# A change to a kernel

A Trainium2 kernel in raw Bass. Each change is traced through the code before it is run; then its result is given, and at the end why.

## The inputs

From the reference program:

~~~python
kernel_name = 'mk_flamingo_gated_d4_seqx_r4_754fd3'
~~~

The reference program's inputs, by name, type and shape:

~~~text
x: float32 [2, 1024, 256]
ctx_1024: float32 [2, 77, 256]
fside_BxSxS2_0: float32 [2, 1024, 77]
mask_Bx1xSxS2_ff0: float32 [2, 1, 1024, 77]
mask_Bx1x1xS2_ff0: float32 [2, 1, 1, 77]
mask_Bx1xSxS2_ik1: int32 [2, 1, 1024, 77]
g_xattn: float32 [4]
g_ffn: float32 [4]
L0_xattn_wq: float32 [256, 16, 64]
L0_xattn_wk: float32 [256, 16, 64]
L0_xattn_wv: float32 [256, 16, 64]
L0_xattn_wo: float32 [16, 64, 256]
L0_ffn_qweights: int32 [6, 256, 256]
L0_ffn_scales: float32 [6, 256, 16]
L0_ffn_biases: float32 [6, 256]
L0_ffn_lora_a: float32 [6, 32, 256]
L0_ffn_lora_b: float32 [6, 256, 32]
L0_ffn_ln_gamma: float32 [3, 256]
L0_ffn_ln_beta: float32 [3, 256]
L1_xattn_Wq: float32 [4, 256, 16, 64]
L1_xattn_Wk: float32 [4, 256, 16, 64]
L1_xattn_Wv: float32 [4, 256, 16, 64]
L1_xattn_Wo: float32 [4, 16, 64, 256]
L1_xattn_Wth: float32 [4, 1, 32]
L1_xattn_bth: float32 [4, 32]
L1_xattn_Wto: float32 [4, 32, 1]
L1_xattn_bto: float32 [4, 1]
L1_xattn_Wf1: float32 [4, 256, 1024]
L1_xattn_bf1: float32 [4, 1024]
L1_xattn_Wf2: float32 [4, 1024, 256]
L1_xattn_bf2: float32 [4, 256]
L1_ffn_gate_w: float32 [8, 256]
L1_ffn_gate_b: float32 [8]
L1_ffn_rms_w: float32 [8]
L1_ffn_w1: float32 [8, 256, 512]
L1_ffn_b1: float32 [8, 512]
L1_ffn_w2: float32 [8, 512, 256]
L1_ffn_b2: float32 [8, 256]
L2_xattn_Wv: float32 [16, 16]
L2_xattn_Wk: float32 [16, 16]
L2_xattn_Wq: float32 [16, 16]
L2_xattn_Wo: float32 [256, 256]
L2_xattn_bo: float32 [256]
L2_ffn_gate_w: float32 [256, 8]
L2_ffn_sh_gate: float32 [256, 512]
L2_ffn_sh_up: float32 [256, 512]
L2_ffn_sh_down: float32 [512, 256]
L2_ffn_rt_gate: float32 [8, 256, 512]
L2_ffn_rt_up: float32 [8, 256, 512]
L2_ffn_rt_down: float32 [8, 512, 256]
L3_xattn_Wq: float32 [256, 256]
L3_xattn_bq: float32 [256]
L3_xattn_Wk: float32 [256, 256]
L3_xattn_bk: float32 [256]
L3_xattn_Wv: float32 [256, 256]
L3_xattn_bv: float32 [256]
L3_xattn_Wo: float32 [256, 256]
L3_xattn_bo: float32 [256]
L3_ffn_g1: float32 [256]
L3_ffn_g2: float32 [256]
L3_ffn_w_down: float32 [256, 128]
L3_ffn_wq: float32 [128, 128]
L3_ffn_wk: float32 [128, 128]
L3_ffn_wv: float32 [128, 128]
L3_ffn_w_up: float32 [128, 256]
L3_ffn_router_w: float32 [256, 8]
L3_ffn_w1: float32 [8, 256, 512]
L3_ffn_w2: float32 [8, 512, 256]
L3_ffn_w3: float32 [8, 256, 512]
~~~

## The kernel

This version passes the check below. Parts that the changes do not touch are left out, as marked.

~~~python
from contextlib import ExitStack
import numpy as np
import concourse.bass as bass
from concourse import mybir
from concourse.alu_op_type import AluOpType as ALU
F32 = mybir.dt.float32
I32 = mybir.dt.int32
BF16 = mybir.dt.bfloat16
ACT = mybir.ActivationFunctionType
AX = mybir.AxisListType
P = 128
B, S, D = 2, 1024, 256
KD = D // P
TB = S // P
NT = B * TB
H, S2 = 16, 77
HK = H * S2
CH = -(-HK // P)
LASTROWS = HK - (CH - 1) * P
HE = H * 64
NTE = HE // P
PAIR = 2 * S2
VPAD = P + PAIR
CTX = B * S2
E, F = 8, 512
FC = F // P
CHUNK = 256
GRP = 512
TG = GRP // P
NG = NT // TG
NEG = -1.0e30
BANK = 512
HD3 = 8
STOP = None
class Queue:
    def __init__(self, eng, sem, step=1):
        self.eng, self.sem, self.step, self.count, self.seen = eng, sem, step, 0, {}
    def wait(self, *marks):
        for mark in marks:
            if mark is None:
                continue
            queue, value = mark
            if self.seen.get(id(queue), 0) < value:
                self.eng.wait_ge(queue.sem, value)
                self.seen[id(queue)] = value
    def mark(self, ins):
        ins.then_inc(self.sem, self.step)
        self.count += self.step
        return (self, self.count)
    def last(self):
        return (self, self.count) if self.count else None
    def __call__(self, build, *after):
        self.wait(self.last(), *after)
        return self.mark(build(self.eng))
class Lane(Queue):
    def __init__(self, sem):
        super().__init__(None, sem, 16)
# ... lines 58 to 60 left out
def build(nc, ctx, a, out):
    def sb(name, shape, dt=F32):
        return ctx.enter_context(nc.sbuf_tensor(name, shape, dt))
    def sem(name):
        return ctx.enter_context(nc.semaphore(name))
    def scratch(name, shape, dt=F32):
        return nc.dram_tensor(name, shape, dt, kind="Internal").ap()
    PE = Queue(nc.tensor, sem("pe_done"))
    V = Queue(nc.vector, sem("vector_done"))
    A = Queue(nc.scalar, sem("scalar_done"))
    G = Queue(nc.gpsimd, sem("gpsimd_done"))
    SP = Queue(nc.sync, sem("sync_unused"))
    dma_lanes = [Lane(sem(f"dma_{n}_landed")) for n in "abcdefghij"]
    dma_a, dma_b, dma_c, dma_d, dma_e, dma_f, *more_lanes = dma_lanes
    gather_lanes = [Lane(sem(f"gather_{n}_landed")) for n in "abcdefgh"]
    dma_lanes += gather_lanes
    lanes = [PE, V, A, G, *dma_lanes]
    def load(lane, dst, src, *after, columns=False):
# ... lines 79 to 84 stand in the diff
                SP.wait(lane.last())
        for q in (PE, V, A, G):
            q.wait(q.last())
        if any(lane.count for lane in gather_lanes):
            for lane in gather_lanes:
                G.wait(lane.last())
            nc.gpsimd.dma_reset(range(gather_lanes[0].sem.num, gather_lanes[-1].sem.num + 1))
        nc.all_engine_barrier()
        for q in lanes:
            if q.count and q is not spare:
                nc.vector.sem_clear(q.sem)
        nc.all_engine_barrier()
        for q in lanes:
            if q is not spare:
                q.count = 0
        for q in (PE, V, A, G, SP):
            q.seen = {}
    x = sb("x", [P, NT, D])
    inner = sb("inner", [P, NT, D])
# ... lines 104 to 107 left out
    prep = sb("prep", [P, 2048 + NTE * B * PAIR + B * (NTE * VPAD + P)])
    shared = sb("shared", [P, 2 * HK + 2 * CH * P])
    prob = shared[:, 0:2 * HK].rearrange("p (n c) -> p n c", n=2)
    probT = shared[:, 2 * HK:].rearrange("p (n c m) -> p n c m", n=2, c=CH)
    xnT = shared[:, 0:KD * NT * P].rearrange("p (k n) -> p k n", k=KD)
    bias = sb("bias", [P, NT, S2])
    ctxT = sb("ctxT", [P, KD, CTX])
    ident = sb("ident", [P, P])
    block = sb("block", [P, 8])
    ones = sb("ones", [P, P])
    small = sb("small", [P, 880])
# ... lines 119 to 121 left out
    gates = sb("gates", [P, NT, E])
    tanh_g = sb("tanh_g", [P, 8])
    xn = sb("xn", [P, 2, D])
    xnTt = sb("xnTt", [P, 2, KD, P])
    qTt = sb("qTt", [P, 2, KD, P])
    row = sb("row", [P, 2, 64])
    psum = ctx.enter_context(nc.psum_tensor("psum", [P, 8, BANK], F32))
    flat = psum[:, :, :].rearrange("p b c -> p (b c)")
# ... lines 130 to 133 left out
    for bt in range(B):
# ... lines 135 to 159 left out
    def collect(src, tile):
        return V(lambda e: e.bn_stats(bn6[:, tile, :], src[:, tile, :]))
    def statistics(src, inside=None, outside=None):
        if id(src) not in collected:
# ... lines 164 to 176 left out
    def normalise(dst, src, t, *after):
        return V(lambda e: e.tensor_scalar(dst, src[:, t, :], meanvar[:, t, 0:1], rstd[:, bass.ds(t, 1)],
                                           ALU.subtract, ALU.mult), *after)
    def turn(src, dst_psum, *after):
        PE.wait(*after)
        for k in range(KD):
            ins = nc.tensor.transpose(dst_psum[:, k * P:(k + 1) * P], src[:, k * P:(k + 1) * P],
                                      ident[:, :])
        return PE.mark(ins)
# ... lines 186 to 206 left out
    def prepare_wide(landed=None):
# ... lines 208 to 212 left out
        for w, scale, dst in ((Wk, 0.125, lambda t, i: kexp[64 * i:64 * i + 64, t, :, S2 * i:S2 * i + S2]),
                                      (Wv, 1.0, lambda t, i: vexp[64 * i:64 * i + 64, :, t * VPAD + P + S2 * i:t * VPAD + P + S2 * i + S2])):
            for t in range(NTE):
                bank, free = ring.take()
                PE.wait(landed, free)
# ... lines 218 to 221 left out
                for i in range(2):
                    src = psum[64 * i:64 * i + 64, bank, 0:CTX].rearrange("p (b c) -> p b c", b=B)
                    r = A(lambda e: e.mul(dst(t, i), src, scale), m)
                ring.give(r)
        for t in range(0, NTE, 2):
            bank, free = ring.take()
            PE.wait(free)
# ... lines 229 to 236 left out
        for t in range(NTE):
            for k in range(KD):
                bank, free = ring.take()
                PE.wait(turned, kv_done, free)
# ... lines 241 to 244 left out
        for bt in range(B):
            for c in range(0, CH, 2):
                bank, free = ring.take()
                PE.wait(free)
# ... lines 249 to 256 left out
    def prepare_narrow(kT_of, vT_of, wo_turned, wo_after, kv_bias, out_bias):
# ... lines 258 to 260 left out
        zeroed = G(lambda e: e.memset(vexp16[:, :, :, :].rearrange("p b g c -> p (b g c)"), 0.0))
        ring = Ring([4, 5, 6, 7])
        for g in range(KD):
            for n, (of, dst) in enumerate(((kT_of, kc), (vT_of, vc))):
                bank, free = ring.take()
                PE.wait(free)
# ... lines 267 to 279 left out
        for bt in range(B):
            for c in range(CH):
                bank, free = ring.take()
                PE.wait(expanded, free, wo_after)
# ... lines 284 to 296 left out
    def attention(stream, pieces, scale, biased, gate, project=None):
# ... lines 298 to 300 left out
        xn_read = [None, None]
# ... lines 302 to 324 left out
        def scores(t, cp):
            par = t % 2
            lhs = xnTt if project is None else qTt
            PE.wait(cp, free_s[par])
# ... lines 329 to 336 left out
        def softmax(t, m):
# ... lines 338 to 342 left out
            src = S_ps
            if biased:
                V(lambda e: e.tensor_tensor(Pb, S_ps, bias[:, t, :].unsqueeze(1).to_broadcast([P, H, S2]),
                                            ALU.add))
                src = Pb
# ... lines 348 to 392 left out
        def residual(t, m):
            o = flat[:, (6 + t % 2) * BANK + D:(6 + t % 2) * BANK + 2 * D]
            free_o[t % 2] = V(lambda e: e.scalar_tensor_tensor(stream[:, t, :], o, gate, stream[:, t, :],
                                                               ALU.mult, ALU.add), m)
            collect(stream, t)
        cp = queries(0, keep_tile(0, turn_tile(0, normal(0))))
        scored = scores(0, cp)
        cp = queries(1, keep_tile(1, turn_tile(1, normal(1))))
        done = None
        for t in range(NT):
# ... lines 403 to 409 left out
            if t + 2 < NT:
                cp = keep_tile(t + 2, turn_tile(t + 2, n))
            parts = turn_probabilities(t, ready)
            if t + 2 < NT:
                cp = queries(t + 2, cp)
            done = weigh_values(t, parts)
        residual(NT - 1, done)
        fence(spare=ahead)
# ... lines 418 to 427 left out
    def experts(acc, slots, func, gated, xT, gate_of, state=None, last=None, feed=None, between=None):
        state = state or fresh_state()
        hring = state["ring"]
        def first(s, landed, g, f):
            w1, w3, _ = slot(s)
# ... lines 433 to 435 left out
            for w in ((w1, w3) if gated else (w1,)):
                bank, free = hring.take()
                i = hring.n
                PE.wait(free, landed)
# ... lines 440 to 458 left out
        def second(s, g, f, n, ready):
            _, _, w2 = slot(s)
            y = flat[:, (4 + 2 * (g % 2)) * BANK:(6 + 2 * (g % 2)) * BANK]
            PE.wait(ready, state["y"][g % 2] if f == 0 else None)
# ... lines 463 to 476 left out
        for s, landed in slots:
            for g in range(NG):
                if feed and s == slots[0][0] and g == 0:
                    feed(0, hring)
                for f in range(FC):
                    n, ready = first(s, landed, g, f)
                    if feed and s == slots[0][0] and g + 1 < NG and f == 0:
# ... lines 484 to 486 left out
                    if behind is not None:
# ... lines 488 to 490 left out
    def fetch_expert(lane, s, w1, w3, w2, b1, *after):
        to1, to3, to2 = slot(s)
        load(lane, to1, w1.rearrange("(k p) f -> p k f", p=P), *after)
        if w3 is not None:
            load(lane, to3, w3.rearrange("(k p) f -> p k f", p=P))
# ... lines 496 to 553 stand in the diff
        V(lambda e: e.tensor_reduce(top, scores_, AX.X, ALU.max))
        V(lambda e: e.tensor_tensor(best, scores_, over(top), ALU.is_equal))
        V(lambda e: e.tensor_tensor(best, best, order.unsqueeze(1).to_broadcast([P, NT, E]), ALU.mult))
        V(lambda e: e.tensor_reduce(rank[:, :], best, AX.X, ALU.max))
# ... lines 558 to 560 left out
    top_b = sb("top_b", [P, NT])
    order = sb("order", [P, E])
    def descending():
# ... lines 564 to 570 stand in the diff
        te = lambda at: SROW[:, at:at + NT * E].rearrange("p (t e) -> p t e", e=E)
        both, place, before, tile_count = te(0), te(128), te(256), te(384)
        per_expert, chunks, first_row, last_chunk = (flat3(E, 512 + E * n) for n in range(4))
# ... lines 574 to 576 left out
        passed = SROW[:, 704:704 + total * (E - 1)].rearrange("p (c e) -> p c e", e=E - 1)
        where = flat3(K * NT, 900).rearrange("p (k t) -> p k t", k=K)
        where_i = flat3(K * NT, 940).bitcast(I32).rearrange("p (k t) -> p k t", k=K)
# ... lines 580 to 585 stand in the diff
            both = chosen[0]
        else:
            V(lambda e: e.tensor_tensor(both, chosen[0], chosen[1], ALU.add))
        both_flat = both.rearrange("p t e -> p (t e)")
        PE.wait(V.last(), G.last())
        nc.tensor.matmul(psum[:, 0, 0:NT * E], earlier, both_flat, start=True, stop=True)
        nc.tensor.matmul(psum[:, 0, NT * E:2 * NT * E], ones[:, :], both_flat, start=True, stop=True)
        m = PE.mark(nc.tensor.matmul(psum[:, 0, 2 * NT * E:2 * NT * E + 1], earlier, ones[:, 0:1], start=True, stop=True))
# ... lines 594 to 631 left out
        xT = flat_inner[:, 1536:1536 + 1024].rearrange("p (s k c) -> p s k c", s=2, k=KD)
        y_out = flat_inner[:, 2560:2560 + 1024].rearrange("p (s n d) -> p s n d", s=2, n=2)
        x_chunk = x_rows.rearrange("(c n p) d -> c p n d", n=2, p=P)
        y_chunk = y_rows.rearrange("(c n p) d -> c p n d", n=2, p=P)
        def fetch_weights(s, chunk, *after):
            G(lambda e: e.tensor_copy(w_row_now[:, s:s + 1], w_row[:, bass.ds(chunk, 1)]), *after)
            G.wait(G.last())
            for n in range(3):
                got_ = gather_lanes[s].mark(nc.gpsimd.indirect_dma_start(
                    slots[s][:, n * 1024:(n + 1) * 1024], None, by_row[n],
                    bass.IndirectOffsetOnAxis(w_row_now[:, s:s + 1], 0)))
            return got_
        def fetch_rows(s, chunk, *after):
            return load((dma_a, dma_b, dma_c)[s], rows_in[:, s, :, :], x_chunk[chunk], *after)
        G.wait(V.last())
        for t in range(NT):
# ... lines 648 to 654 stand in the diff
        for s in range(2):
            fetch_rows(s, s, sent)
        fence()
        with nc.Fori(0, turns) as i:
            ring = Ring([0, 1, 2, 3])
            hid_read = [None] * 4
            state = {"n": 0}
# ... lines 662 to 664 left out
            def turn_rows(c):
                s, par = c % 3, c % 2
                bank = psum[:, 6 + par, :]
                PE.wait(landed_x[c], xT_bank.get(c - 2))
# ... lines 669 to 677 left out
            def first(c, j):
                s, par = c % 3, c % 2
                bank, free = ring.take()
                PE.wait(free, landed_w[c], turned[c])
# ... lines 682 to 694 left out
            def second(c, j, n, ready):
                s, par = c % 3, c % 2
                w = slots[s][:, 2048:3072].rearrange("p (j d) -> p j d", j=FC)
                PE.wait(ready, y_free.get(c - 2))
# ... lines 699 to 709 left out
            for c in range(per_turn):
                for j in range(FC):
# ... lines 712 to 721 left out
                    if j == 2 and c + 1 < per_turn:
                        turn_rows(c + 1)
            second(*behind)
            fence()
        back = (inner, shared[:, 0:NT * D].rearrange("p (t d) -> p t d", t=NT))
        arrived = {}
        for q in range(0, NT, 4):
            for k in range(K):
                lane = gather_lanes[K * (q // 4) + k]
                for t in range(q, q + 4):
                    arrived[k, q] = lane.mark(nc.gpsimd.indirect_dma_start(
                        back[k][:, t, :], None, y_rows, bass.IndirectOffsetOnAxis(where_i[:, k, t:t + 1], 0)))
        for t in range(NT):
# ... lines 735 to 750 stand in the diff
            o = load(dma_a, out[bt].rearrange("(t p) d -> p t d", p=P), x[:, bt * TB:(bt + 1) * TB, :])
        SP.wait(o)
    def head64(ap):
        return ap.rearrange("(k p) n h -> p k (n h)", p=P)
    def begins(stage):
        return STOP is None or (STOP[1] < stage <= STOP[0])
    if begins(0):
        load(dma_c, bias[:, :, :], a["mask_Bx1xSxS2_ff0"][:, 0].rearrange("b (t p) s -> p (b t) s", p=P))
# ... lines 759 to 765 left out
    def quantised_ffn():
        NL, R = 6, 32
# ... lines 768 to 794 left out
        for n in range(2 * NL):
            j, h, i = n // 2, n % 2, n % 2
            bank, free = ring.take()
            PE.wait(free)
            m = PE.mark(nc.tensor.transpose(psum[0:R, bank, 0:P], lb[:, j, h, :], ident[:, :]))
            cp = A(lambda e: e.copy(lbT[:, i, :], psum[0:R, bank, 0:P]), m, lb_read[i])
            PE.wait(cp)
# ... lines 802 to 807 left out
            tr = turn(wf[:, i, :], psum[:, bank, 0:D], w)
# ... lines 809 to 812 left out
        with nc.Fori(0, 3) as blk:
            turned_tile = [xnTt[:, 0], xnTt[:, 1], qTt[:, 0], qTt[:, 1]]
            for layer in range(2):
                ring = Ring([0, 1, 2, 3, 4, 5, 6, 7])
                lhs_read = [None] * 4
                waiting = []
                def product(t, bank, cp):
                    PE.wait(cp)
                    y = psum[:, bank, D:2 * D]
                    for k in range(KD):
                        ins = nc.tensor.matmul(y, turned_tile[t % 4][:, k, :], WT[:, 2 * blk + layer, k, :],
                                               start=(k == 0), stop=(k == KD - 1))
                    m = PE.mark(ins)
                    lhs_read[t % 4] = m
                    if layer == 0:
                        ring.free[bank] = V(lambda e: e.tensor_tensor(z[:, t, :], y, brow[:, 2 * blk, :], ALU.add), m)
                        V(lambda e: e.bn_stats(bn6[:, t, :], z[:, t, :]))
                        G(lambda e: e.tensor_tensor(inner[:, t, :], inner[:, t, :], brow[:, 2 * blk + 1, :], ALU.add), m)
                        V(lambda e: e.bn_aggr(meanvar[:, t, :], bn6[:, t, :]))
                    else:
                        ring.free[bank] = V(lambda e: e.tensor_tensor(inner[:, t, :], y, inner[:, t, :], ALU.add), m, G.last())
                for t in range(NT):
                    bank, free = ring.take()
                    if layer == 0:
                        tr = turn(inner[:, t, :], psum[:, bank, 0:D], free)
                        cp = A(lambda e: e.copy(turned_tile[t % 4].rearrange("p k c -> p (k c)"), psum[:, bank, 0:D]),
                               tr, lhs_read[t % 4])
                    else:
                        n = V(lambda e: e.tensor_scalar(z[:, t, :], z[:, t, :], meanvar[:, t, 0:1], rstd[:, t:t + 1],
                                                        ALU.subtract, ALU.mult))
                        tr = turn(z[:, t, :], psum[:, bank, 0:D], n, free)
                        for k in range(KD):
                            cp = A(lambda e: e.activation(turned_tile[t % 4][:, k, :], psum[:, bank, k * P:(k + 1) * P],
                                                          ACT.Gelu, bias=beta[:, bass.ds(blk, 1), k],
                                                          scale=gamma[:, bass.ds(blk, 1), k]), tr, lhs_read[t % 4])
                    waiting.append((t, bank, cp))
                    if len(waiting) > 2:
                        product(*waiting.pop(0))
                for w in waiting:
# ... lines 852 to 867 left out
    def decoder():
        K = 32
        mask = small[:, 0:B * S2].rearrange("p (b s) -> p b s", b=B)
        wth, bth, wto, bto = (small[:, 160 + 32 * n:192 + 32 * n] for n in range(4))
        b2 = small[:, 320:320 + D]
# ... lines 873 to 908 left out
        for _ in range(K + 1):
            first_distance.step()
        fence()
        with nc.Fori(0, 4) as layer:
# ... lines 913 to 925 left out
            xn_read = [None, None]
# ... lines 927 to 951 left out
    def one_gate_experts():
        gw = small[0:E, 600:600 + D]
        b2 = small[0:E, 600:600 + D]
        def fetch(lane, s, e, *after):
            return fetch_expert(lane, s, a["L1_ffn_w1"][e], None, a["L1_ffn_w2"][e], a["L1_ffn_b1"][e], *after)
        fetch(ahead, 0, 0)
        got = load(dma_b, gw, a["L1_ffn_gate_w"])
        load(dma_b, rms_w[:, :], bcast(a["L1_ffn_rms_w"], E))
        got = load(dma_b, b_gate, a["L1_ffn_gate_b"].rearrange("(o e) -> o e", o=1))
        for k in range(KD):
            PE.wait(got)
# ... lines 963 to 971 stand in the diff
        V(lambda e: e.tensor_scalar(top_a[:, :], top_a[:, :], 1.0 / E, float(np.finfo(np.float32).eps), ALU.mult, ALU.add))
        A(lambda e: e.activation(top_a[:, :], top_a[:, :], ACT.Sqrt), V.last())
        V(lambda e: e.reciprocal(top_a[:, :], top_a[:, :]), A.last())
        V(lambda e: e.tensor_tensor(sq, logits[:, :, :], over(top_a[:, :]), ALU.mult))
        V(lambda e: e.tensor_tensor(sq, sq, rms_w[:, :].unsqueeze(1).to_broadcast([P, NT, E]), ALU.mult))
# ... lines 977 to 984 left out
        V(lambda e: e.tensor_scalar(gates[:, :, 0], top_a[:, :], tanh_g[:, 5:6], None, ALU.mult))
        PE.wait(got)
        m = PE.mark(nc.tensor.matmul(psum[:, 0, 0:D], ones[0:E, :], b2, start=True, stop=True))
        for t in range(NT):
# ... lines 989 to 996 stand in the diff
        PE.wait(landed)
        m = PE.mark(nc.tensor.matmul(psum[:, bank, 0:P], lhs, rhs, start=True, stop=True))
        b3 = block[:, :].unsqueeze(2).to_broadcast([P, 8, 16])
        V(lambda e: e.tensor_tensor(dst.rearrange("p (h c) -> p h c", h=8),
                                    psum[:, bank, 0:P].rearrange("p (h c) -> p h c", h=8), b3, ALU.mult), m)
    def shared_head_attention():
# ... lines 1003 to 1008 left out
        mask_i = prep[:, 7000:7000 + NT * S2].bitcast(I32).rearrange("p (t s) -> p t s", t=NT)
        for n, name in enumerate(("Wk", "Wq", "Wv")):
            got = load(dma_a, raw[:, n, :], a["L2_xattn_" + name])
# ... lines 1012 to 1023 left out
        for k in range(KD):
            PE.wait(got_o)
            for o in range(KD):
                ins = nc.tensor.transpose(psum[:, 2 + k, o * P:(o + 1) * P], wo_rows[:, o, k * P:(k + 1) * P], ident[:, :])
            turned_ = V(lambda e: e.tensor_copy(woT[:, k, :], psum[:, 2 + k, 0:D]), PE.mark(ins))
        def projection(n):
            def of(dst, g):
                PE.wait(V.last())
                return PE.mark(nc.tensor.matmul(dst, bd[:, n, :], ctxT[:, g, :], start=True, stop=True))
            return of
        prepare_narrow(projection(0), projection(1), woT, turned_, None, bo)
        fence()
        attention(x, NARROW, 1.0 / 16.0, True, tanh_g[:, 2:3])
# ... lines 1037 to 1050 stand in the diff
        V(lambda e: e.tensor_scalar(top_a[:, :], top_a[:, :], 1.0, None, ALU.add), A.last())
        V(lambda e: e.reciprocal(top_a[:, :], top_a[:, :]))
# ... lines 1053 to 1059 stand in the diff
    def biased_attention():
        w = [weights[:, n * KD * D:(n + 1) * KD * D].rearrange("p (k d) -> p k d", k=KD) for n in range(4)]
        kv_bias = weights[:, 2400:2404]
        bq = weights[:, 2404:2406]
        bo = weights[:, 2410:2410 + D]
        for n, name in enumerate(("Wq", "Wk", "Wv", "Wo")):
            got = load(dma_a, w[n], a["L3_xattn_" + name].rearrange("(k p) d -> p k d", p=P))
        for g in range(KD):
            for n, name in enumerate(("bk", "bv")):
# ... lines 1069 to 1073 left out
        V.wait(got_b, got)
        def projection(n):
            def of(dst, g):
                PE.wait(got)
# ... lines 1078 to 1084 left out
        def project(par, so, after):
            PE.wait(after)
# ... lines 1087 to 1091 left out
            for g in range(KD):
                r = A(lambda e: e.activation(qTt[:, par, g, :], so[:, g * P:(g + 1) * P], ACT.Identity,
                                             bias=bq[:, g:g + 1]), m)
# ... lines 1095 to 1098 left out
    def latent_block():
        L = H * HD3
# ... lines 1101 to 1104 left out
        SLOTS, TURN = 4, H
# ... lines 1106 to 1108 left out
        heads = weights[0:ROWS, 0:SLOTS * S].bitcast(BF16).rearrange("p (n s c) -> p n s c", n=2, s=SLOTS)
        values = weights[:, 4096:4096 + NT * H * 9].rearrange("p (t h c) -> p t h c", t=NT, h=H)
        small_w = weights[:, 6400:8192]
        PT_COLS = sum(S - j * P for j in range(TB))
        expT = prep[:, 0:2 * PT_COLS].rearrange("p (n c) -> p n c", n=2)
        Kflat = Kt[:, :, :, :].rearrange("p b k c -> p (b k c)")
        Vflat = Vt[:, :, :, :].rearrange("p b c d -> p (b c d)")
        cosT, sinT = Kflat[:, 0:S], Kflat[:, S:2 * S]
        masks = Kflat[:, 2 * S:2 * S + 192].bitcast(BF16).rearrange("p (n c) -> p n c", n=3)
        causal, causalT, ident16 = (masks[:, n, :] for n in range(3))
        mrow = Kflat[0:TB, 3 * S:3 * S + 2 * P].rearrange("p (n c) -> p n c", n=2)
        mparts = Kflat[0:TB, 3 * S + 2 * P:3 * S + 5 * P].bitcast(BF16).rearrange("p (n a c) -> p n a c", n=2, a=PARTS)
# ... lines 1121 to 1127 stand in the diff
        gain = small_w[:, 256:260].rearrange("p (n k) -> p n k", n=2)
        rope = prep[:, 1024:1024 + 4 * GRP].rearrange("p (n c) -> p n c", n=4)
        split = prep[:, 3072:3072 + 2 * PARTS * S].bitcast(BF16).rearrange("p (n a c) -> p n a c", n=2, a=PARTS)
        attended = shared[:, 0:NT * L].rearrange("p (t l) -> p t l", t=NT)
        maxima = row[:, :, 0:TB]
        shares = row[:, :, 16:16 + TB]
        load(dma_a, cosT, a["rope_cos"])
        load(dma_a, sinT, a["rope_sin"])
        load(dma_b, wd, a["L3_ffn_w_down"].rearrange("(k p) l -> p k l", p=P))
        for n, name in enumerate(("wq", "wk", "wv")):
            load(dma_b, wqkv[:, n, :], a["L3_ffn_" + name])
        load(dma_b, w_up, a["L3_ffn_w_up"])
        for n, name in enumerate(("g1", "g2")):
            got = load(dma_b, gain[:, n, :], a["L3_ffn_" + name].rearrange("(k p) -> p k", p=P), columns=True)
# ... lines 1142 to 1151 left out
        for t in range(NT):
            normalise(inner[:, t, :], x, t)
            collect(inner, t)
        collected.add(id(inner))
        def mean_square_statistics():
            statistics(inner, EPS)
# ... lines 1158 to 1162 left out
        mean_square_statistics()
        for n in range(2):
            w = wqkv[:, n, :].rearrange("p (j two) -> p j two", two=2)
# ... lines 1166 to 1194 stand in the diff
                if a_ < PARTS - 1:
                    V(lambda e: e.tensor_tensor(src, src, split[:, n, a_, :], ALU.subtract), part)
            for a_ in range(PARTS):
                for bt in range(B):
                    stored = load(dma_a, qk_parts[n, a_, bt * H:(bt + 1) * H].rearrange("h c s -> (h c) s"),
                                  split[:, n, a_, bt * S:(bt + 1) * S], part)
# ... lines 1201 to 1204 left out
        fence()
        def fetch_head(slot_, index, *after):
# ... lines 1207 to 1216 left out
        with nc.Fori(0, B * H // TURN) as i:
            free = [None, None]
            ring = Ring([4, 5])
            landed = {0: None, 1: None, 2: None}
            values_read, sums_read, exp_read, out_free = [None, None], [None, None], [None, None], None
            state = {"n": 0, "out_free": None}
            def score_maximum(h, t):
# ... lines 1224 to 1226 left out
                PE.wait(free[n % 2], landed[h])
# ... lines 1228 to 1237 left out
            def maxima_rows(h):
                bank, fr = ring.take()
                PE.wait(maximum_known[h], fr)
                tr = PE.mark(nc.tensor.transpose(psum[0:TB, bank, 0:P], maxima[:, h % 2, :], ident[:, :]))
# ... lines 1242 to 1245 left out
                A.wait(rows.get(h - 2))
# ... lines 1247 to 1284 left out
            def divide(h):
# ... lines 1286 to 1294 left out
                dst = attended.rearrange("p (b t) (h c) -> p b t h c", b=B, h=H)[:, i // (H // TURN), :,
# ... lines 1296 to 1309 left out
            for h in range(TURN + 1):
# ... lines 1311 to 1327 left out
                    done_exp[h] = A.last()
                if h >= 1:
                    exp_read[(h - 1) % 2] = values_read[(h - 1) % 2] = m
# ... lines 1331 to 1358 stand in the diff
        A(lambda e: e.activation(p, p, ACT.Exp), V.last())
        V.wait(A.last())
        first_best(first_, p, top_a[:, :], order[:, :])
        V(lambda e: e.scalar_tensor_tensor(left, first_, -2.0, p, ALU.mult, ALU.add))
        first_best(second_, left, top_b[:, :], order[:, :])
        V(lambda e: e.tensor_tensor(rank[:, :], top_a[:, :], top_b[:, :], ALU.add))
        V(lambda e: e.reciprocal(rank[:, :], rank[:, :]))
# ... lines 1366 to 1379 stand in the diff
    angle = freq[:, None] * np.arange(S, dtype=np.float32)[None, :]
    rows = np.tile(np.repeat(angle, 2, axis=0), (H, 1))
    return np.cos(rows).astype(np.float32), np.sin(rows).astype(np.float32)
def kernel(**inputs):
# ... lines 1384 to 1387 left out
    for name, value in inputs.items():
        v = np.ascontiguousarray(value)
        arrays["in_" + name] = v
        aps[name] = nc.dram_tensor("in_" + name, v.shape, _TYPES[v.dtype.kind], kind="ExternalInput").ap()
# ... lines 1392 to 1398 left out
~~~

## The check

Each version is built for the chip and then run in the instruction-level simulator with its race detector on. The run must end, and the outputs must be finite and agree with the reference within bounds. A version can fail by a data race, a semaphore race, a deadlock, NaN or inf, wrong values, a read of memory that it has not written, or a refusal by the build. The simulator fills memory that was never written with NaN and refuses most reads of bytes that still belong to an earlier tile.

## Change 1, to the kernel above

~~~diff
--- before.py
+++ after.py
@@ -79,6 +79,7 @@
         SP.wait(*after)
         return lane.mark(SP.eng.dma_start(dst, src, allow_slow_non_contiguous=columns))
     ahead = dma_f
+    clearing = Lane(sem("clearing_landed"))
     def fence(spare=None):
         for lane in dma_lanes:
             if lane is not spare:
@@ -496,58 +497,48 @@
         if b1 is not None:
             load(lane, bias1[:, s, :], b1.rearrange("(f p) -> p f", p=P), columns=True)
         return load(lane, to2, w2.rearrange("(f p) d -> p f d", p=P))
-    def expert_pairs(acc, fetch, func, gated, xT, gate_of):
-        with nc.Fori(0, E // 2) as i:
+    def all_experts(acc, fetch, func, gated, xT, gate_of):
+        per_turn = 4
+        with nc.Fori(0, E // per_turn) as i:
             state = fresh_state()
-            got1 = fetch(dma_b, 1, 2 * i + 1)
-            experts(acc, [(0, None)], func, gated, xT, lambda s, tile: gate_of(2 * i, tile), state)
-            fetch(dma_a, 0, (2 * i + 2) % E, PE.last(), A.last())
-            experts(acc, [(1, got1)], func, gated, xT, lambda s, tile: gate_of(2 * i + 1, tile), state, last=1)
+            landed = {0: None, 1: fetch(dma_b, 1, per_turn * i + 1)}
+            for n in range(per_turn):
+                experts(acc, [(n % 2, landed[n])], func, gated, xT, lambda s, tile: gate_of(per_turn * i + n, tile),
+                        state, last=n % 2 if n == per_turn - 1 else None)
+                if n + 2 <= per_turn:
+                    landed[n + 2] = fetch((dma_a, dma_b)[n % 2], n % 2, (per_turn * i + n + 2) % E, PE.last(), A.last())
             fence(spare=ahead)
         collected.add(id(acc))
-    def feed_input(src, dst, per_tile=None, gain=None):
-        with nc.Fori(0, B) as bt:
-            xn_read = [None, None]
-            read = [None, None]
-            for t in range(TB):
-                par = t % 2
-                tile = bt * TB + t
-                bank = flat[:, par * BANK:(par + 1) * BANK]
-                n = normalise(xn[:, par, :], src, tile, xn_read[par])
-                tr = turn(xn[:, par, :], bank[:, 0:D], n, read[par])
-                xn_read[par] = tr
-                A.wait(tr)
-                if gain is None:
-                    read[par] = A(lambda e: e.copy(dst[:, :, bass.ds(tile * P, P)],
-                                                   bank[:, 0:D].rearrange("p (k c) -> p k c", k=KD)))
-                else:
-                    for k in range(KD):
-                        read[par] = A(lambda e: e.mul(dst[:, k, bass.ds(tile * P, P)], bank[:, k * P:(k + 1) * P],
-                                                      gain[:, k:k + 1]))
-                if per_tile:
-                    read[par] = per_tile(tile, par, bank, read[par])
-            fence(spare=ahead)
+    def feed_input(src, dst, route=None):
+        xn_read, read = [None, None], [None] * 4
+        waiting = []
+        o = psum[:, 7, 0:NT * E].rearrange("p (t e) -> p t e", e=E)
+        def product(t, cp):
+            PE.wait(cp)
+            if route == "bias":
+                nc.tensor.matmul(o[:, t, :], ones[0:1, :], b_gate, start=True, stop=False)
+            for k in range(KD):
+                ins = nc.tensor.matmul(o[:, t, :], dst[:, k, t * P:(t + 1) * P], w_gate[:, k, :],
+                                       start=(k == 0 and route != "bias"), stop=(k == KD - 1))
+            return PE.mark(ins)
+        for t in range(NT):
+            par = t % 2
+            bank = psum[:, t % 4, 0:D]
+            n = normalise(xn[:, par, :], src, t, xn_read[par])
+            xn_read[par] = turn(xn[:, par, :], bank, n, read[t % 4])
+            read[t % 4] = A(lambda e: e.copy(dst[:, :, t * P:(t + 1) * P], bank.rearrange("p (k c) -> p k c", k=KD)),
+                            xn_read[par])
+            waiting.append((t, read[t % 4]))
+            if route and len(waiting) > 2:
+                product(*waiting.pop(0))
+        if route:
+            for w in waiting:
+                m = product(*w)
+            V(lambda e: e.tensor_copy(logits[:, :, :], o), m)
     logits = sb("logits", [P, NT, E])
     wide = small[:, 0:4 * NT * E].rearrange("p (n t e) -> p n t e", n=4, e=E)
     w_gate = small[:, 4 * NT * E:4 * NT * E + KD * E].rearrange("p (k e) -> p k e", k=KD)
     b_gate = small[0:1, 4 * NT * E + KD * E:4 * NT * E + KD * E + E]
-    def router(with_bias, gain=None):
-        def work(tile, par, bank, after):
-            A.wait(after)
-            if gain is None:
-                A(lambda e: e.copy(xnTt[:, par, :, :].rearrange("p k c -> p (k c)"), bank[:, 0:D]))
-            else:
-                for k in range(KD):
-                    A(lambda e: e.mul(xnTt[:, par, k, :], bank[:, k * P:(k + 1) * P], gain[:, k:k + 1]))
-            PE.wait(A.last())
-            o = bank[:, D:D + E]
-            if with_bias:
-                nc.tensor.matmul(o, ones[0:1, :], b_gate, start=True, stop=False)
-            for k in range(KD):
-                ins = nc.tensor.matmul(o, xnTt[:, par, k, :], w_gate[:, k, :], start=(k == 0 and not with_bias),
-                                       stop=(k == KD - 1))
-            return A(lambda e: e.copy(logits[:, tile, :], o), PE.mark(ins))
-        return work
     def over(v):
         return v.unsqueeze(2).to_broadcast([P, NT, E])
     def first_best(best, scores_, top, order):
@@ -564,7 +555,8 @@
         for e_ in range(E):
             G(lambda e: e.memset(order[:, e_:e_ + 1], float(E - e_)))
     SROW = prep[:, 4096:]
-    def routed(K, turns, per_turn, x_rows, y_rows, w1, w3, w2, chosen, gain, gate_of, rows_of, meanwhile):
+    def routed(K, turns, per_turn, x_rows, y_rows, w1, w3, w2, chosen, gain, gate_of, send, rows_of, meanwhile,
+               finished=None):
         total = turns * per_turn
         assert total >= K * NT * P // CHUNK + E - 1 and per_turn % 3 == 0
         flat3 = lambda n, at: SROW[:, at:at + n]
@@ -580,6 +572,7 @@
         w_row = flat3(total, 980).bitcast(I32)
         w_row_now = flat3(3, 1010).bitcast(I32)
         earlier = qTt[:, 0, 0, :]
+        G.wait(clearing.last())
         G(lambda e: e.affine_select(out=earlier, in_=ones[:, :], compare_op=ALU.is_ge, fill=0.0, base=-1,
                                     pattern=[[1, P]], channel_multiplier=-1))
         if K == 1:
@@ -648,7 +641,7 @@
             G.wait(rows_of(t))
             for k in range(K):
                 sent = gather_lanes[3].mark(nc.gpsimd.indirect_dma_start(
-                    x_rows, bass.IndirectOffsetOnAxis(where_i[:, k, t:t + 1], 0), inner[:, t, :], None))
+                    x_rows, bass.IndirectOffsetOnAxis(where_i[:, k, t:t + 1], 0), send[:, t, :], None))
         for s in range(2):
             fetch_weights(s, s)
         meanwhile()
@@ -735,16 +728,18 @@
             for k in range(K):
                 V(lambda e: e.scalar_tensor_tensor(x[:, t, :], back[k][:, t, :], gate_of(k, t), x[:, t, :],
                                                    ALU.mult, ALU.add), arrived[k, t // 4 * 4])
-            collect(x, t)
+            if finished:
+                finished(t, V.last())
+            else:
+                collect(x, t)
         collected.add(id(x))
         fence()
-    def clear_rows(dst):
+    def clear_rows(*matrices):
         zeros = qTt[:, :, :, :].rearrange("p n k c -> p (n k c)")
-        V(lambda e: e.memset(zeros, 0.0))
-        view = dst.rearrange("(n p) d -> p n d", p=P)
-        n = view.shape[1]
-        for at in range(0, n, 2):
-            load(ahead, view[:, at:at + 2, :], zeros.rearrange("p (n d) -> p n d", n=2), V.last())
+        zeroed = V(lambda e: e.memset(zeros, 0.0))
+        for dst in matrices:
+            view = dst.rearrange("(p n r) d -> p n (r d)", p=P, r=2)
+            load(clearing, view, zeros.unsqueeze(1).to_broadcast([P, view.shape[1], 2 * D]), zeroed)
     def finish():
         o = None
         for bt in range(B):
@@ -963,9 +958,8 @@
             m = PE.mark(nc.tensor.transpose(psum[:, k, 0:E], gw[:, k * P:(k + 1) * P], ident[0:E, 0:E]))
             A(lambda e: e.copy(w_gate[:, k, :], psum[:, k, 0:E]), m)
         statistics(x, 1e-5)
-        fence()
-        feed_input(x, xnT, router(True))
-        got = load(dma_b, b2, a["L1_ffn_b2"])
+        feed_input(x, xnT, "bias")
+        got = load(dma_b, b2, a["L1_ffn_b2"], PE.last())
         sq = wide[:, 0]
         V(lambda e: e.tensor_tensor(sq, logits[:, :, :], logits[:, :, :], ALU.mult))
         V(lambda e: e.tensor_reduce(top_a[:, :], sq, AX.X, ALU.add))
@@ -989,8 +983,11 @@
             V(lambda e: e.scalar_tensor_tensor(x[:, t, :], psum[:, 0, 0:D], gates[:, t, 0:1], x[:, t, :],
                                                ALU.mult, ALU.add), m)
         fence()
-        expert_pairs(x, fetch, ACT.Gelu, False, lambda s: xnT, lambda e, tile: gates[:, tile, 0:1])
+        all_experts(x, fetch, ACT.Gelu, False, lambda s: xnT, lambda e, tile: gates[:, tile, 0:1])
     rms_w = sb("rms_w", [P, E])
+    L2_rows, L3_rows = ([scratch(f"{layer}_{what}", (chunks_ * CHUNK, D)) for what in ("sorted", "results")]
+                        for layer, chunks_ in (("L2", 15), ("L3", 24)))
+    clear_rows(L2_rows[0], L3_rows[0])
     if begins(3):
         one_gate_experts()
     def block_diagonal(dst, lhs, rhs, bank, landed):
@@ -1037,14 +1034,14 @@
     if begins(4):
         shared_head_attention()
     def best_expert():
-        x_rows, y_rows = (scratch(n, (15 * CHUNK, D)) for n in ("L2_sorted", "L2_results"))
+        x_rows, y_rows = L2_rows
         fetch_expert(ahead, 1, a["L2_ffn_sh_gate"], a["L2_ffn_sh_up"], a["L2_ffn_sh_down"], None)
         descending()
-        load(dma_b, w_gate, a["L2_ffn_gate_w"].rearrange("(k p) e -> p k e", p=P))
-        clear_rows(x_rows)
+        got = load(dma_b, w_gate, a["L2_ffn_gate_w"].rearrange("(k p) e -> p k e", p=P))
         statistics(x, 1e-5)
-        fence(spare=ahead)
-        feed_input(x, xnT, router(False))
+        V.wait(got)
+        PE.wait(got)
+        feed_input(x, xnT, "plain")
         best = wide[:, 0]
         first_best(best, logits[:, :, :], top_a[:, :], order[:, :])
         A(lambda e: e.activation(top_a[:, :], top_a[:, :], ACT.Exp, scale=-1.0), V.last())
@@ -1053,7 +1050,7 @@
         V(lambda e: e.tensor_tensor(rstd[:, :], rstd[:, :], top_a[:, :], ALU.mult))
         fence()
         routed(1, 5, 3, x_rows, y_rows, a["L2_ffn_rt_gate"], a["L2_ffn_rt_up"], a["L2_ffn_rt_down"], [best], None,
-               lambda k, t: tanh_g[:, 6:7], lambda t: normalise(inner[:, t, :], x, t),
+               lambda k, t: tanh_g[:, 6:7], inner, lambda t: normalise(inner[:, t, :], x, t),
                lambda: experts(x, [(1, None)], ACT.Silu, True, lambda s: xnT, lambda s, tile: tanh_g[:, 6:7]))
     if begins(5):
         best_expert()
@@ -1121,7 +1118,7 @@
         head_values = Kflat[:, 4 * S + P:4 * S + P + 2 * TB * 9].rearrange("p (n t c) -> p n t c", n=2, c=9)
         sums = Vflat[0:9, 0:2 * S].rearrange("p (n c) -> p n c", n=2)
         qT, kT = Vflat[:, 0:NT * P], Vflat[:, NT * P:2 * NT * P]
-        cT = Vflat[:, 2 * NT * P:2 * NT * P + 2 * GRP].rearrange("p (n c) -> p n c", n=2)
+        cT = prep[:, 6144:6144 + NT * P].rearrange("p (g c) -> p g c", g=NG)
         wd = prep[:, 0:KD * L].rearrange("p (k l) -> p k l", k=KD)
         wqkv = prep[:, 256:256 + 5 * L].rearrange("p (n l) -> p n l", n=5)
         w_up = small_w[:, 0:D]
@@ -1166,29 +1163,36 @@
             sw = wqkv[:, 3 + n, :].rearrange("p (j two) -> p j two", two=2)
             V(lambda e: e.tensor_scalar(sw[:, :, 0], w[:, :, 1], -1.0, None, ALU.mult), got)
             V(lambda e: e.tensor_scalar(sw[:, :, 1], w[:, :, 0], 1.0, None, ALU.mult))
-        fence()
-        feed_input(inner, xnT, gain=gain[:, 0, :])
-        cT_read = None
+        for k in range(KD):
+            V(lambda e: e.tensor_scalar(wd[:, k, :], wd[:, k, :], gain[:, 0, k:k + 1], None, ALU.mult))
+        PE.wait(got, V.last())
+        feed_input(inner, xnT)
+        PE.wait(A.last(), V.last())
+        bank_read = [None, None]
         for g in range(NG):
-            par = g % 2
             for k in range(KD):
-                ins = nc.tensor.matmul(psum[:, 0, :], wd[:, k, :], xnT[:, k, g * GRP:(g + 1) * GRP],
+                ins = nc.tensor.matmul(psum[:, g, :], wd[:, k, :], xnT[:, k, g * GRP:(g + 1) * GRP],
                                        start=(k == 0), stop=(k == KD - 1))
-            cp = A(lambda e: e.copy(cT[:, par, :], psum[:, 0, :]), PE.mark(ins))
-            PE.wait(cp, cT_read)
-            for n, w in enumerate((0, 3, 1, 4)):
-                m = PE.mark(nc.tensor.matmul(psum[:, 1 + n, :], wqkv[:, w, :], cT[:, par, :], start=True, stop=True))
+            cp = A(lambda e: e.copy(cT[:, g, :], psum[:, g, :]), PE.mark(ins))
+        PE.wait(cp)
+        pair_read = [None] * 3
+        for g in range(NG):
+            at = (g * GRP) % S
+            for n, dst in enumerate((qT, kT)):
+                pair = (2 * g + n) % 3
+                PE.wait(pair_read[pair])
+                for i, w in enumerate(((0, 3), (1, 4))[n]):
+                    m = PE.mark(nc.tensor.matmul(psum[:, 2 * pair + i, :], wqkv[:, w, :], cT[:, g, :], start=True, stop=True))
+                V(lambda e: e.tensor_tensor(rope[:, 2 * n, :], psum[:, 2 * pair, :], cosT[:, at:at + GRP], ALU.mult), m)
+                pair_read[pair] = V(lambda e: e.tensor_tensor(rope[:, 2 * n + 1, :], psum[:, 2 * pair + 1, :],
+                                                              sinT[:, at:at + GRP], ALU.mult))
+                V(lambda e: e.tensor_tensor(dst[:, g * GRP:(g + 1) * GRP], rope[:, 2 * n, :], rope[:, 2 * n + 1, :], ALU.add))
+            PE.wait(bank_read[g % 2])
             for t in range(TG):
-                mv = PE.mark(nc.tensor.matmul(psum[:, 5, t * P:(t + 1) * P], cT[:, par, t * P:(t + 1) * P],
+                mv = PE.mark(nc.tensor.matmul(psum[:, 6 + g % 2, t * P:(t + 1) * P], cT[:, g, t * P:(t + 1) * P],
                                               wqkv[:, 2, :], start=True, stop=True))
-            at = (g * GRP) % S
-            for n, dst in ((0, qT), (2, kT)):
-                V(lambda e: e.tensor_tensor(rope[:, n, :], psum[:, 1 + n, :], cosT[:, at:at + GRP], ALU.mult), m)
-                V(lambda e: e.tensor_tensor(rope[:, n + 1, :], psum[:, 2 + n, :], sinT[:, at:at + GRP], ALU.mult))
-                V(lambda e: e.tensor_tensor(dst[:, g * GRP:(g + 1) * GRP], rope[:, n, :], rope[:, n + 1, :], ALU.add))
-            cT_read = A(lambda e: e.copy(values[:, g * TG:(g + 1) * TG, :, 0:HD3],
-                                         psum[:, 5, :].rearrange("p (t h c) -> p t h c", t=TG, h=H)), mv)
-            PE.wait(V.last(), cT_read)
+            bank_read[g % 2] = A(lambda e: e.copy(values[:, g * TG:(g + 1) * TG, :, 0:HD3],
+                                                  psum[:, 6 + g % 2, :].rearrange("p (t h c) -> p t h c", t=TG, h=H)), mv)
         for n, src in enumerate((qT, kT)):
             for a_ in range(PARTS):
                 part = A(lambda e: e.copy(split[:, n, a_, :], src), V.last())
@@ -1331,28 +1335,35 @@
                     keep_sums(h - 1, m)
             divide(TURN - 1)
             fence()
-        oT_read, free = [None, None], [None, None]
-        for t in range(NT):
-            par = t % 2
-            bank = psum[:, par, :]
-            PE.wait(free[par])
-            tr = PE.mark(nc.tensor.transpose(bank[:, 0:P], attended[:, t, :], ident[:, :]))
-            cp = A(lambda e: e.copy(xnTt[:, par, 0, :], bank[:, 0:P]), tr, oT_read[par])
-            PE.wait(cp)
-            m = PE.mark(nc.tensor.matmul(bank[:, D:2 * D], xnTt[:, par, 0, :], w_up, start=True, stop=True))
-            oT_read[par] = m
-            free[par] = V(lambda e: e.tensor_tensor(inner[:, t, :], bank[:, D:2 * D], inner[:, t, :], ALU.add), m)
-            collect(inner, t)
+        oT = prep[:, 0:2 * GRP].rearrange("p (n c) -> p n c", n=2)
+        copied, y_read, oT_read = {}, [None, None], {}
+        for g in range(NG + 1):
+            if g < NG:
+                PE.wait(copied.get(g - 2))
+                for t in range(TG):
+                    ins = nc.tensor.transpose(psum[:, g % 2, t * P:(t + 1) * P], attended[:, g * TG + t, :], ident[:, :])
+                copied[g] = A(lambda e: e.copy(oT[:, g % 2, :], psum[:, g % 2, :]), PE.mark(ins), oT_read.get(g - 2))
+            if g >= 1:
+                par = (g - 1) % 2
+                y = flat[:, (4 + 2 * par) * BANK:(6 + 2 * par) * BANK].rearrange("p (t d) -> p t d", t=TG)
+                PE.wait(copied[g - 1], y_read[par])
+                for t in range(TG):
+                    ins = nc.tensor.matmul(y[:, t, :], oT[:, par, t * P:(t + 1) * P], w_up, start=True, stop=True)
+                oT_read[g - 1] = PE.mark(ins)
+                for t in range(TG):
+                    tile = (g - 1) * TG + t
+                    y_read[par] = V(lambda e: e.tensor_tensor(inner[:, tile, :], y[:, t, :], inner[:, tile, :], ALU.add),
+                                    oT_read[g - 1])
+                    collect(inner, tile)
         mean_square_statistics()
-        gain2 = small[:, 600:602]
-        V(lambda e: e.tensor_copy(gain2, gain[:, 1, :]))
-        fence()
-        x_rows, y_rows = (scratch(n, (24 * CHUNK, D)) for n in ("L3_sorted", "L3_results"))
-        clear_rows(x_rows)
+        x_rows, y_rows = L3_rows
+        for k in range(KD):
+            V(lambda e: e.tensor_scalar(w_gate[:, k, :], w_gate[:, k, :], gain[:, 1, k:k + 1], None, ALU.mult))
         row_gain = small[:, 604:606]
         load(dma_e, row_gain, a["L3_ffn_g2"].rearrange("(p k) -> p k", k=KD))
-        fence(spare=ahead)
-        feed_input(inner, xnT, router(False, gain2), gain=gain2)
+        PE.wait(V.last())
+        fence()
+        feed_input(inner, xnT, "plain")
         p, first_, second_, left = (wide[:, n] for n in range(4))
         V(lambda e: e.tensor_reduce(top_a[:, :], logits[:, :, :], AX.X, ALU.max))
         V(lambda e: e.tensor_tensor(p, logits[:, :, :], over(top_a[:, :]), ALU.subtract))
@@ -1366,14 +1377,22 @@
         for k, top in enumerate((top_a, top_b)):
             V(lambda e: e.tensor_tensor(gates[:, :, k], top[:, :], rank[:, :], ALU.mult))
             V(lambda e: e.tensor_scalar(gates[:, :, k], gates[:, :, k], tanh_g[:, 7:8], None, ALU.mult))
-        for t in range(NT):
-            V(lambda e: e.scalar_tensor_tensor(x[:, t, :], inner[:, t, :], tanh_g[:, 7:8], x[:, t, :], ALU.mult, ALU.add))
-        fence()
+        send = shared[:, 0:NT * D].rearrange("p (t d) -> p t d", t=NT)
+        def residual():
+            for t in range(NT):
+                V(lambda e: e.scalar_tensor_tensor(x[:, t, :], inner[:, t, :], tanh_g[:, 7:8], x[:, t, :],
+                                                   ALU.mult, ALU.add))
+            SP.wait(V.last())
+        def store(t, mark):
+            load(dma_e, out[t // TB].rearrange("(t p) d -> p t d", p=P)[:, t % TB, :], x[:, t, :], mark)
+        PE.wait(V.last())
+        V.wait(PE.last())
         routed(2, 4, 6, x_rows, y_rows, a["L3_ffn_w1"], a["L3_ffn_w3"], a["L3_ffn_w2"], [first_, second_], row_gain,
-               lambda k, t: gates[:, t, k:k + 1], lambda t: normalise(inner[:, t, :], inner, t), lambda: None)
+               lambda k, t: gates[:, t, k:k + 1], send, lambda t: normalise(send[:, t, :], inner, t), residual, store)
     if begins(7):
         latent_block()
-    finish()
+    else:
+        finish()
 _TYPES = {"f": F32, "i": I32}
 def rotation_tables():
     freq = np.float32(1.0) / np.float32(10000.0) ** (np.arange(0, HD3, 2, dtype=np.float32) / np.float32(HD3))
~~~

### Trace

**Step 1. Hunks in order.**
- New lane `clearing`, with its own semaphore, absent from `dma_lanes` and `lanes`.
- `expert_pairs` becomes `all_experts`: four experts per turn, two turns, slots 0 and 1, lanes `dma_a` and `dma_b`.
- `feed_input` is unrolled: 16 tiles, no loop and no fence, PSUM banks 0 to 3 for transposes, bank 7 for logits. `router` goes.
- `routed` gains `send` and `finished`, and `G.wait(clearing.last())`.
- `clear_rows` takes several matrices, with one broadcast DMA each.
- L1 loses a fence; the `b2` load waits on PE.
- Both scratch pairs are made, and the first matrix of each is cleared, before stage 3.
- L2 loses `fence(spare=ahead)`; `V.wait(got)` and `PE.wait(got)` come in.
- Latent: `cT` moves to `prep`; the gain goes into `wd` and `w_gate`; PSUM use is regrouped; the output product goes by groups.
- The L3 tail scatters from `shared`, stores each tile, and drops `finish`.

**Step 2. `clearing`.** L2: 3840 rows split as (128, 15, 2), so the view is [128, 15, 512]. L3: 6144 rows give [128, 24, 512]. `zeros` is 2·2·128 = 512 wide and is broadcast over the middle dimension, so the shapes agree. The destination names each element once; only the source repeats, which the Trainium skill's DMA page allows. Two loads bring the lane to 32. Fences neither clear its semaphore nor zero its count, so `G.wait(clearing.last())` asks for the full 32 both times. Can `qTt` be overwritten while the DMAs still read it? The first printed write after the memset is `earlier`, which follows that wait. Some lines of `prepare_narrow` and `experts` that might touch it are left out.

**Step 3. `all_experts`.** Turn 0: slot 1 receives expert 1.
- n=0 runs slot 0, then fetches expert 2 into slot 0 after `PE.last(), A.last()`.
- n=1 waits `landed[1]`, then fetches expert 3 into slot 1.
- n=2 waits `landed[2]`, then fetches expert 4 into slot 0.
- n=3 has n+2=5, so there is no fetch, and `last=1`.

The fence waits for both lanes. Turn 1 starts with expert 4 in slot 0 and fetches expert 5 into slot 1; its n=2 fetch is (4+4)%8 = 0, harmless. Could two fetches on `dma_b` fill one wait? The second is issued only after PE finishes n=1, which had already waited for the first. The lambda reads `n` while its own `experts` call runs, so the gate index is current.

**Step 4. `feed_input` itself.** Tile 0 writes bank 0, tile 3 bank 3, and tile 4 bank 0 again after `read[0]`. `xn` half 0 is rewritten at t=2 after `xn_read[0]`, tile 0's transpose. Products trail by two tiles and wait on their own copy. Do the 16 logit groups in bank 7 disturb one another? Each has its start flag and completes before the next starts in that bank, and the PSUM page says a start clears bits, not data. The vector engine reads bank 7 only after the last product's mark `m`. Sound.

**Step 5. L1 without its fence.** Bank 0 held a gate-weight transpose that the scalar engine copies to `w_gate`. Does tile 0's transpose overwrite it early? It waits for a `normalise` that uses `rstd`; if `statistics` makes that through a scalar-engine square root, as the printed `top_a` code does, the copies are ordered first. Those lines are left out. `product(0)` reads `w_gate` after waiting on a later scalar mark, and that queue waits on its own last mark at every call. `rms_w` is read after `m`, on a PE that had waited `got`. The `b2` load overwrites `gw` after `PE.last()`. No hole in the printed lines.

**Step 6. L2 without its fence.** What did `fence(spare=ahead)` order? In its place stand `V.wait(got)` and `PE.wait(got)`, where `got` is the `w_gate` DMA alone. Just before, `descending()` issues eight `G(lambda e: e.memset(order[:, e_:e_ + 1], float(E - e_)))`, so `order` is written by GpSimd. After the logits copy, `first_best(best, logits[:, :, :], top_a[:, :], order[:, :])` runs on the vector engine: its third instruction multiplies by `order.unsqueeze(1)`.

Is there a wait from G to V between them?
- `load` of `w_gate` has no after-marks, so SP does not wait on G.
- `feed_input` is fully printed: its waits name vector, PE and scalar marks only.
- The first four instructions of `first_best` carry no mark, so each waits on V's own last alone.
- The next `fence()` comes after these reads.
- `statistics` lies between, partly left out; its visible helper `collect` uses the vector engine.

The earlier code had the old fence here, with `G.wait(G.last())` in effect and two all-engine barriers. The Trainium skill's overview says engines are independent processors that synchronise only through semaphores. Nothing printed orders the eight memsets before the read of `order`. In time the memsets would probably finish long before 16 tiles are transposed, so values would be right, but the accesses are unordered.

**Step 7. Latent projection.** `prep` is 2048+2464+4768 = 9280 columns, and `cT` ends at 8192. `cT` overlaps `split`; the scalar engine writes `split` after its last `values` copy, which waited for the last `mv`, so PE is done with `cT`. Pairs (2g+n)%3 use banks 0 to 5 behind `pair_read`; banks 6 and 7 stand behind `bank_read`. `PE.wait(cp)` covers banks 0 to 3 from the first pass.

**Step 8. Latent tail.** `oT` halves are guarded by `oT_read.get(g - 2)`, transpose banks by `copied.get(g - 2)`, and product banks 4 to 7 by `y_read`. Is `order` unordered here as well? A full fence precedes this `first_best`, so no. `send` overwrites `xnT` after `PE.wait(V.last())` and `V.wait(PE.last())`. Gathers back into `shared` follow the fences of `routed`. Stores wait on each tile's vector mark, and the closing fence waits for `dma_e`, so dropping `finish` loses no rows.

**Step 9. Weighing.** One fault stands: the GpSimd memsets of `order` against the vector read in the L2 `first_best`, with no semaphore path in the printed lines. It does not depend on timing for a detector that follows synchronisation. The hidden body of `statistics` is the remaining way for it to be ordered. The forecast is a reported data race on `order`.

Verdict before the run: it fails with a data race (chance of passing: 19 in 100).

### Result

The version failed with a data race.

~~~text
RaceCondition: Single-core race (core 0)
READ(order) without proper synchronization with prior op WRITE(order) which is Pool instruction #64, but this READ is only synchronized with Pool instructions through #63.
Prior Instruction I-8582 :  PL Memset out=[dt.float32@order_set:[[8, 128], [1, 1]]] mode=Const constant=1090519040  update:S[gpsimd_done]++1
Current Instruction I-8821 : DVE TensorTensor wait:S[vector_done]>=37 out=[dt.float32@small_set:[[880, 128], [1, 128]]] in=[dt.float32@small_set:[[880, 128], [1, 128]], dt.float32@order_set:[[8, 128], [0, 16], [1, 8]]] op=AluOpType.mult  update:S[vector_done]++1
~~~

## Trying a fix

Step 6 found this fault. Pool instruction #64 is the first memset of `order` (1090519040 is 8.0, so `e_` is 0); I-8821, the multiply in `first_best`, is synchronised only through #63. V must wait for `G.last()`. The latent block's removed fence likely left `cosT` and `values` similarly exposed.

~~~diff
--- before.py
+++ after.py
@@ -1040,5 +1040,5 @@
         got = load(dma_b, w_gate, a["L2_ffn_gate_w"].rearrange("(k p) e -> p k e", p=P))
         statistics(x, 1e-5)
-        V.wait(got)
+        V.wait(got, G.last())
         PE.wait(got)
         feed_input(x, xnT, "plain")
@@ -1169,4 +1169,6 @@
         feed_input(inner, xnT)
         PE.wait(A.last(), V.last())
+        V.wait(dma_a.last())
+        A.wait(G.last())
         bank_read = [None, None]
         for g in range(NG):
~~~

`G.last()` follows all eight memsets, because each G call waits for the one before, so the multiply is ordered after every write of `order`. The two latent waits cover the tables loaded on `dma_a` and earlier GpSimd writes. All three waits name increments already issued, so no cycle arises and no space is used. The remaining risk is another race hidden by the first, in the regrouped latent block or its tail. Chance of passing: 75 in 100.

The patched version passed the check.

The pass confirms that the wait on `G.last()` in `best_expert` closes the reported race (not run on a chip). It cures the fault without restoring the fence, giving up only V's freedom to start ahead of the `order` memsets. The latent waits on `dma_a` and GpSimd rest on a guess at left-out lines, and they may add more order than needed.

## Why change 1 failed

The deciding rule is from the Trainium skill's overview: engines order each other only through semaphores, and unsynchronised access to the same memory is a real hazard. Before the change, `fence(spare=ahead)` and the fence inside the old `feed_input` protected the read, through `q.wait(q.last())` on G and all-engine barriers. A chip is exposed to stale `order` values, though the short memsets would likely finish first (not run).

The trace in hindsight. The trace's forecast was right, and step 6 decided it: it named the writes, the reading instruction and the missing wait from G to V.

Recounting gives 32 for `clearing`, 9280 columns for `prep`, an end of 8192 for `cT`, and fetches of experts 2, 3 and 4 in turn 0.

Steps 6 and 9 leaned on the left-out part of `statistics`; the result settles that it does not order `order`. Steps 2 and 5 also leaned on left-out lines; the patched version keeps the same code there, and the check found no fault in it. Step 6's remark that "values would be right" is a timing guess, not run.

The trace did not weigh the `fence()` removed before `feed_input(inner, xnT)` in the latent block. The patched version adds waits after that call. Step 9's "One fault stands" is therefore shown only for the reported one.

To carry over. When a fence is removed and replaced by waits on named marks, list every buffer that each engine or DMA read or wrote before it, including small constant tables made by GpSimd. Then check that each later access that conflicts with one of those, a read of what was written or a write over what was read or written, is ordered after it, for example by its own wait or through a chain of other waits.
